# A change to a kernel

A Trainium2 kernel in Tile for eight cores. Each change is traced through the code before it is run; then its result is given, and at the end why.

## The inputs

From the reference program:

~~~python
kernel_name = 'mk_adaln_ffn_d1_seqx_r2_a36507'
~~~

The reference program's inputs, by name, type and shape, before any split over the cores:

~~~text
x: bfloat16 [4, 1024, 1024]
fside_BxSxS_0: bfloat16 [4, 1024, 1024]
cond_512: bfloat16 [4, 256]
L0_cond_w: bfloat16 [1024]
L0_cond_u: bfloat16 [1024]
L0_ffn_weight: bfloat16 [1024, 1024]
L0_ffn_bias: bfloat16 [1024]
~~~

## The kernel

This version passes the check below.

~~~python
from concourse import mybir, bass
from concourse.libnrt import PhysicalAddress, logical_to_physical_core_id, get_dma_mask_from_physical
from concourse.masks import make_identity
AF = mybir.ActivationFunctionType
OP = mybir.AluOpType
AX = mybir.AxisListType
ET = mybir.EngineType
BF = mybir.dt.bfloat16
F32 = mybir.dt.float32
CORES = ("core_a", "core_b", "hbm")
NB = 4
ORDER = """
Ta0 c1 cpe kca0 cw cs Tb0 c2 eka0 ce va0 kcb0 vb0 c3 ekb0 T1
wsg id0a0 v1 sl0 id0b0 sd0a0 wred kc1 X0 ekva0 c4 euk0 id10 ekvb0 wd X1
wpe0 sd0b0 c5 ek1 in00 wpe1 cu sd10 c7 xb02 ekm1 c6 wcp1 cde0 sn00 wcp0
eukve0 wbc in10 lne0 sn10 cdo0 rqe0 eukvo0 id01 lno0 euk1 id11 ekv1 rqo0 sd01 cne0
tabS cno0 sd11 xb10 in01 sig0 nmo0 in11 X2 xb00 nme0 sig1 a2a0 X3 sig2 sn01
xb01 T2 sig3 g10 eukvo1 g00 cde1 v2 cdo1 kc2 xb13 f0a0 tabE sn11 eukve1 aek2
f0b0 xb11 ek2 f1a0 o00 id02 lne1 snd00 sd02 f1b0 lno1 rqe1 o10 cne1 ekv2 rqo1
nme1 cno1 nmo1 sl2 T3 snd10 a2a1 id12 euk2 in02 eukve2 in12 sd12 v3 kc3 cde2
aek3 g01 cdo2 sn02 ek3 g11 f0a1 sn12 id03 lne2 id13 eukvo2 f0b1 lno2 rqe2 cne2
sd03 ekv3 rqo2 o01 cno2 nme2 sl3 snd01 f1a1 nmo2 f1b1 a2a2 euk3 sd13 in03 eukve3
o11 in13 snd11 cde3 sn03 cdo3 lne3 g02 sn13 lno3 g12 f0a2 rqo3 rqe3 cne3 eukvo3
nme3 f0b2 xb12 cno3 o02 snd02 nmo3 f1a2 a2a3 f1b2 xb03 o12 g03 snd12 g13 f0a3
f0b3 o0x3 o0y3 f1a3 snd0x3 snd0y3 f1b3 o1x3 o1y3 snd1x3 snd1y3
""".split()
GATE = 'VGGV'
WCOPY = 'S'
EKV_POOL = '123'
EUK = 'dass'
INJ_DVE = '23'
C4 = 'G'
WRED = 'S'
WSG = 'V'
E30 = 10686474581524.463
def input_shard_spec():
    return {
        "x": (None, CORES, None),
        "fside_BxSxS_0": (None, None, CORES),
        "L0_cond_w": (CORES,),
        "L0_cond_u": (CORES,),
        "L0_ffn_weight": (CORES, None),
    }
def kernel(tc, ins, outs):
    nc = tc.nc
    V, S, G, T, SP = nc.vector, nc.scalar, nc.gpsimd, nc.tensor, nc.sync
    x, kv, cond = ins["x"], ins["fside_BxSxS_0"], ins["cond_512"]
    w, u = ins["L0_cond_w"], ins["L0_cond_u"]
    wt, bias = ins["L0_ffn_weight"], ins["L0_ffn_bias"]
    out = outs[0]
    groups = [list(range(8))]
    with (
        tc.sbuf_pool(name="const", bufs=1) as cp,
        tc.sbuf_pool(name="work", bufs=2) as wp,
        tc.psum_pool(name="ptr", bufs=2) as ptr,
        tc.psum_pool(name="pu", bufs=2) as pu,
        tc.psum_pool(name="pf", bufs=2) as pf,
        tc.psum_pool(name="po", bufs=2) as po,
    ):
        wall = cp.tile([128, 8, 1024], BF, name="wall")
        arecv = [cp.tile([128, 8, 128], BF, name=f"arecv{b}") for b in range(NB)]
        pieces = [
            [(i * n, n) for i in range(1024 // n)] for n in (512, 512, 512, 256)
        ]
        orecv = [
            [cp.tile([128, 7, n], BF, name=f"orecv{b}_{lo}") for lo, n in pieces[b]] for b in range(NB)
        ]
        kload0 = [cp.tile([128, 4, 128], BF, name=f"kload0{h}") for h in range(2)]
        kload = [None] + [cp.tile([128, 8, 128], BF, name=f"kload{b}") for b in range(1, NB)]
        xrow = [cp.tile([128, 1024], BF, name=f"xrow{b}") for b in range(NB)]
        wsb = cp.tile([128, 1024], BF, name="wsb")
        condr = cp.tile([NB, 256], BF, name="condr")
        wu = cp.tile([128, 2], BF, name="wu")
        biasb = cp.tile([128, 1024], BF, name="biasb")
        def load_k0(h):
            SP.dma_start(out=kload0[h][:], in_=kv[0, h * 512 : (h + 1) * 512].rearrange("(p j) c -> p j c", j=4))
        def load_k(b):
            SP.dma_start(out=kload[b][:], in_=kv[b].rearrange("(p j) c -> p j c", j=8))
        with tc.manual_schedule(engines={ET.SP}):
            load_k0(0)
            SP.dma_start(out=condr[:], in_=cond[:, :])
            load_k0(1)
            SP.dma_start(out=wu[:, 0:1], in_=w[:].rearrange("(c o) -> c o", o=1))
            SP.dma_start(out=wu[:, 1:2], in_=u[:].rearrange("(c o) -> c o", o=1))
            load_k(1)
            SP.dma_start(out=wsb[:], in_=wt[:, :])
            for b in range(NB):
                SP.dma_start(out=xrow[b][:], in_=x[b])
            SP.dma_start(out=biasb[:], in_=bias[:].rearrange("(o f) -> o f", o=1).broadcast_to([128, 1024]))
            load_k(2)
            load_k(3)
        pid = SP.partition_id()
        ident = cp.tile([128, 128], BF, name="ident")
        make_identity(nc, ident[:])
        def small(name, n=NB, p=128):
            return cp.tile([p, n], F32, name=name)
        ones, sums, sdiag = small("ones", 128, NB), small("sums", 1, NB), small("sdiag", NB, NB)
        tf, dec, dec2, fac, lnfac, cap, lnf, lna = (small(n) for n in ("tf", "dec", "dec2", "fac", "lnfac", "cap", "lnf", "lna"))
        half1, slackb, uf, eu, kcap, ew, e1, tiny, thirty, lnhalf, asum, al2 = (
            small(n, 1) for n in ("half1", "slackb", "uf", "eu", "kcap", "ew", "e1", "tiny", "thirty", "lnhalf", "asum", "al2")
        )
        diag = [cp.tile([128, 128], BF, name=f"diag{b}") for b in range(NB)]
        sgn = cp.tile([128, 1024], BF, name="sgn")
        wdiag = cp.tile([128, 128], BF, name="wdiag")
        wmine = cp.tile([128, 1024], BF, name="wmine")
        sig = [cp.tile([128, 8, 128], BF, name=f"sig{b}") for b in range(NB)]
        dummy = cp.tile([128, 256], BF, name="dummy")
        xb = [[cp.tile([128, 512], F32, name=f"xb{b}{h}") for h in range(2)] for b in range(NB)]
        aek = {}
        for b in map(int, INJ_DVE):
            aek[b] = [cp.tile([128, 513], BF, name=f"aek{b}{e}") for e in range(2)]
            G.memset(aek[b][0][:, 512:513], 0.0)
            G.memset(aek[b][1][:, 0:1], 0.0)
        st = [dict() for _ in range(NB)]
        g = {}
        ops = {}
        with (
            tc.collective(
                replica_groups=groups,
                shared_outs=[wall[:]] + [t[:] for t in arecv] + [t[:] for ts in orecv for t in ts],
                sems=1 + NB + sum(len(p) for p in pieces) + 3,
            ) as cc,
            tc.manual_schedule(engines={ET.Activation, ET.PE, ET.DVE, ET.Pool, ET.SP}),
        ):
            sw, sa, so, loc = cc.sems[0], cc.sems[1 : 1 + NB], cc.sems[1 + NB : -3], cc.sems[-3:]
            sent = []
            def warm(n):
                ps = po.tile([128, 512], F32, name="pout")
                for _ in range(n):
                    T.matmul(ps[:, 0:256], dummy[:, 0:128], dummy[:], start=True, stop=True)
            def c1():
                V.tensor_reduce(sums[:], condr[:], AX.X, OP.add)
                V.tensor_scalar(sdiag[:], ident[0:NB, 0:NB], sums[:, 0:1], None, OP.mult)
            def cpe():
                g["pc"] = pu.tile([128, NB], F32, name="pc", tag="u")
                T.matmul(g["pc"][:], ones[:], sdiag[:], start=True, stop=True)
            def cw():
                S.activation(ew[:], wu[:, 0:1], AF.Exp)
                S.activation(e1[:], ew[:], AF.Exp, scale=-1.0, bias=lnhalf[:, 0:1])
            def c2():
                V.tensor_scalar(tf[:], g["pc"][:], -1.0, 80.0, OP.mult, OP.min)
            def ce():
                S.activation(tf[:], tf[:], AF.Exp)
            def c3():
                V.tensor_scalar(tf[:], tf[:], 1.0, None, OP.add)
                V.reciprocal(tf[:], tf[:])
                V.tensor_scalar(dec[:], tf[:], 1.0, e1[:, 0:1], OP.add, OP.mult)
                V.tensor_scalar(diag[0][:], ident[:], dec[:, 0:1], None, OP.mult)
                V.tensor_tensor(dec2[:], dec[:], dec[:], OP.mult)
            def cs():
                V.tensor_copy(uf[:], wu[:, 1:2])
                V.tensor_scalar(slackb[:], uf[:], -1.0, 30.0, OP.mult, OP.add)
                V.tensor_scalar(kcap[:], slackb[:], 30.0, 88.0, OP.max, OP.min)
            def cu():
                S.activation(eu[:], uf[:], AF.Exp)
            def c4():
                eng = G if C4 == "G" else V
                eng.tensor_scalar(fac[:], tf[:], 0.2, 0.8, OP.mult, OP.add)
                eng.tensor_scalar(cap[:], fac[:], 1e8, None, OP.mult)
                for b in range(1, NB):
                    eng.tensor_scalar(diag[b][:], ident[:], dec[:, b : b + 1], None, OP.mult)
            def c7():
                S.activation(lnf[:], tf[:], AF.Ln, scale=0.5, bias=half1[:, 0:1])
            def c6():
                V.tensor_scalar(lna[:], lnf[:], ew[:, 0:1], None, OP.subtract)
            def c5():
                S.activation(lnfac[:], fac[:], AF.Ln)
            def wred():
                if WRED == "S":
                    S.activation(wmine[:], wsb[:], AF.Abs, accum_out=asum[:, 0:1])
                else:
                    V.tensor_reduce(asum[:], wsb[:], AX.X, OP.add, apply_absolute_value=True)
            def wsg():
                (G if WSG == "G" else V).tensor_scalar(sgn[:], wsb[:], 0.0, 0.5, OP.is_ge, OP.subtract)
            def wd():
                V.tensor_scalar(al2[:], asum[:], 2.0 / 1024.0, None, OP.mult)
                V.tensor_scalar(wdiag[:], ident[:], al2[:, 0:1], None, OP.mult)
            def wpe(h):
                g[h] = po.tile([128, 512], F32, name="pout")
                for i in range(4):
                    cb = h * 4 + i
                    T.matmul(g[h][:, i * 128 : (i + 1) * 128], sgn[:, cb * 128 : (cb + 1) * 128], wdiag[:], start=True, stop=True)
            def wcp(h):
                cols = slice(h * 512, (h + 1) * 512)
                if WCOPY == "S":
                    S.activation(wmine[:, cols], g[h][:], AF.Copy)
                else:
                    V.tensor_copy(wmine[:, cols], g[h][:])
            def wbc():
                inc = cc.remote_dma_broadcast_einops(wall[:], wmine[:], remote_sem=sw, repeat="R p f -> S p R f")
                cc.wait_inc(sw, inc, acquire=[wall[:]])
            def sig_t(b):
                pt = ptr.tile([128, 8, 128], BF, name="pt")
                for j in range(8):
                    T.transpose(pt[:, j, :], xrow[b][:, j * 128 : (j + 1) * 128], ident[:])
                st[b]["sigt"] = pt
            def sigmoid(b):
                S.activation(sig[b][:], st[b]["sigt"][:], AF.Sigmoid)
            def interleave(t):
                return t.rearrange("c e (p j) -> c e j p", j=2)
            def t0(h):
                pt = st[0][f"pt{h}"] = ptr.tile([128, 2, 2, 128], BF, name="pt")
                for j in range(4):
                    T.transpose(pt[:, j % 2, j // 2, :], kload0[h][:, j, :], ident[:])
            def kc0(h):
                kc = st[0][f"kc{h}"] = cp.tile([128, 2, 256], BF, name=f"kc0{h}")
                V.tensor_scalar(interleave(kc[:]), st[0][f"pt{h}"][:], 30.0, None, OP.min)
            def v0(h):
                if h == 0:
                    st[0]["v"] = wp.tile([128, 2, 512], BF, name="v", bufs=3)
                S.activation(interleave(st[0]["v"][:, :, 256 * h : 256 * h + 256]), st[0][f"pt{h}"][:], AF.Copy)
            def ek0(h):
                ek = st[0][f"ek{h}"] = cp.tile([128, 2, 256], BF, name=f"ek0{h}")
                S.activation(ek[:], st[0][f"kc{h}"][:], AF.Exp)
            def ekv0(h):
                if h == 0:
                    st[0]["ekv"] = wp.tile([128, 2, 512], BF, name="ekv")
                cols = slice(256 * h, 256 * h + 256)
                V.tensor_tensor(st[0]["ekv"][:, :, cols], st[0][f"ek{h}"][:], st[0]["v"][:, :, cols], OP.mult)
            def id00(h):
                ea, eb = st[0]["ek0"], st[0].get("ek1")
                up = st[0][f"ud0{h}"] = pu.tile([128, 512], F32, name="up", tag="u")
                cur = ea if h == 0 else eb
                T.matmul(up[:, 0:256], ident[:], cur[:, 0, :], start=True, stop=False)
                if h == 1:
                    T.matmul(up[:, 0:1], diag[0][:], ea[:, 1, 255:256], start=False, stop=False)
                T.matmul(up[:, 1:256], diag[0][:], cur[:, 1, 0:255], start=False, stop=True)
            def sd00(h):
                a2 = dec2[:, 0:1].broadcast_to([128, 256])
                if h == 0:
                    st[0]["rd0"] = wp.tile([128, 512], BF, name="rd0")
                res = st[0]["rd0"]
                cols = slice(256 * h, 256 * h + 256)
                V.tensor_tensor_scan(
                    res[:, cols], a2, st[0][f"ud0{h}"][:, 0:256], 0.0 if h == 0 else res[:, 255:256], OP.mult, OP.add
                )
            def id10():
                ea, eb = st[0]["ek0"], st[0]["ek1"]
                up = st[0]["ud1"] = pu.tile([128, 512], F32, name="up", tag="u")
                T.matmul(up[:, 0:256], ident[:], ea[:, 1, :], start=True, stop=False)
                T.matmul(up[:, 256:512], ident[:], eb[:, 1, :], start=False, stop=False)
                T.matmul(up[:, 0:255], diag[0][:], ea[:, 0, 1:256], start=False, stop=False)
                T.matmul(up[:, 255:511], diag[0][:], eb[:, 0, :], start=False, stop=True)
            def front_t(b):
                pt = ptr.tile([128, 2, 4, 128], BF, name="pt")
                for j in range(8):
                    T.transpose(pt[:, j % 2, j // 2, :], kload[b][:, j, :], ident[:])
                st[b]["pt"] = pt
            def front_v(b):
                v = wp.tile([128, 2, 512], BF, name="v", bufs=3)
                S.activation(v[:].rearrange("c e (p j) -> c e j p", j=4), st[b]["pt"][:], AF.Copy)
                st[b]["v"] = v
            def front_kc(b):
                st[b]["kc"] = wp.tile([128, 2, 512], BF, name="kc")
                V.tensor_scalar(st[b]["kc"][:], st[b]["v"][:], kcap[:, 0:1] if EUK[b] == "a" else 30.0, None, OP.min)
            def front_ek(b):
                st[b]["ek"] = st[b]["E"] = wp.tile([128, 2, 512], BF, name="E")
                S.activation(st[b]["ek"][:], st[b]["kc"][:], AF.Exp)
            def front_ekm(b):
                st[b]["ek"] = wp.tile([128, 2, 512], BF, name="ekm", bufs=1)
                V.tensor_scalar(st[b]["ek"][:], st[b]["E"][:], E30, None, OP.min)
            def front_aek(b):
                S.activation(aek[b][0][:, 0:512], st[b]["kc"][:, 0, :], AF.Exp, bias=lna[:, b : b + 1])
                S.activation(aek[b][1][:, 1:513], st[b]["kc"][:, 1, :], AF.Exp, bias=lna[:, b : b + 1])
            def front_ekv(b):
                st[b]["ekv"] = wp.tile([128, 2, 512], BF, name="ekv")
                eng = G if str(b) in EKV_POOL else V
                eng.tensor_tensor(st[b]["ekv"][:], st[b]["ek"][:], st[b]["v"][:], OP.mult)
            def front_sl(b):
                st[b]["sl"] = wp.tile([128, 2, 512], F32, name="slack", bufs=1)
                if EUK[b] == "d":
                    V.tensor_scalar(st[b]["sl"][:], st[b]["v"][:], uf[:, 0:1], 30.0, OP.add, OP.min)
                else:
                    S.activation(st[b]["sl"][:], st[b]["v"][:], AF.Relu, scale=-1.0, bias=slackb[:, 0:1])
            def front_euk(b):
                st[b]["euk"] = wp.tile([128, 2, 512], BF, name="euk")
                if EUK[b] == "a":
                    V.tensor_scalar(st[b]["euk"][:], st[b]["E"][:], eu[:, 0:1], E30, OP.mult, OP.min)
                elif EUK[b] == "d":
                    S.activation(st[b]["euk"][:], st[b]["sl"][:], AF.Exp)
                else:
                    S.activation(st[b]["euk"][:], st[b]["sl"][:], AF.Exp, scale=-1.0, bias=thirty[:, 0:1])
            def front_eukv(b, e):
                st[b][f"eukv{e}"] = wp.tile([128, 512], BF, name=f"eukv{e}")
                G.tensor_tensor(st[b][f"eukv{e}"][:], st[b]["euk"][:, e, :], st[b]["v"][:, e, :], OP.mult)
            SRC = {"d": "ek", "n": "ekv"}
            def inject(b, nm, back):
                if b == 0 and nm == "d":
                    return id10()
                d, src = diag[b][:], st[b][SRC[nm]]
                if nm == "d" and b in aek:
                    up = st[b][f"u{nm}{back}"] = wp.tile([128, 512], BF, name=f"ub{back}")
                    if back:
                        V.tensor_tensor(up[:], src[:, 1, :], aek[b][0][:, 1:513], OP.add)
                    else:
                        V.tensor_tensor(up[:], src[:, 0, :], aek[b][1][:, 0:512], OP.add)
                    return
                up = pu.tile([128, 512], F32, name="up", tag="u")
                if not back:
                    T.matmul(up[:], ident[:], src[:, 0, :], start=True, stop=False)
                    T.matmul(up[:, 1:512], d, src[:, 1, 0:511], start=False, stop=True)
                else:
                    T.matmul(up[:], ident[:], src[:, 1, :], start=True, stop=False)
                    T.matmul(up[:, 0:511], d, src[:, 0, 1:512], start=False, stop=True)
                st[b][f"u{nm}{back}"] = up
            def scan(b, nm, back):
                a2 = dec2[:, b : b + 1].broadcast_to([128, 512])
                up = st[b][f"u{nm}{back}"]
                res = wp.tile([128, 512], BF, name=f"r{nm}{back}")
                if not back:
                    V.tensor_tensor_scan(res[:], a2, up[:], 0.0, OP.mult, OP.add)
                else:
                    V.tensor_tensor_scan(res[:, ::-1], a2, up[:, ::-1], 0.0, OP.mult, OP.add)
                st[b][f"r{nm}{back}"] = res
            def combine(b, nm, e):
                d = diag[b][:]
                ctr = st[b]["euk"][:, e, :] if nm == "d" else st[b][f"eukv{e}"][:]
                fe, bo = st[b][f"r{nm}0"], st[b][f"r{nm}1"]
                ps = pf.tile([128, 512], F32, name="ps", tag="f")
                T.matmul(ps[:], ident[:], ctr, start=True, stop=False)
                T.matmul(ps[:], d if e else ident[:], fe[:], start=False, stop=False)
                T.matmul(ps[:], ident[:] if e else d, bo[:], start=False, stop=True)
                st[b][f"c{nm}{e}"] = ps
            def ln(b, e):
                st[b][f"ln{e}"] = wp.tile([128, 512], F32, name=f"ln{e}", bufs=1)
                S.activation(st[b][f"ln{e}"][:], st[b][f"cd{e}"][:], AF.Ln, bias=tiny[:, 0:1])
            def rq(b, e):
                st[b][f"rq{e}"] = wp.tile([128, 512], BF, name=f"rq{e}")
                S.activation(st[b][f"rq{e}"][:], st[b][f"ln{e}"][:], AF.Exp, scale=-1.0, bias=lnfac[:, b : b + 1])
            def num(b, e):
                if "at" not in st[b]:
                    st[b]["at"] = wp.tile([128, 8, 128], BF, name="at")
                atv = st[b]["at"][:].rearrange("c s q -> c (s q)").rearrange("c (m e) -> c e m", e=2)
                V.scalar_tensor_tensor(atv[:, e, :], st[b][f"rq{e}"][:], cap[:, b : b + 1], st[b][f"cn{e}"][:], OP.min, OP.mult)
            def a2a(b):
                inc = cc.remote_dma_broadcast_einops(arecv[b][:], st[b]["at"][:], remote_sem=sa[b], rearrange="R p S q -> S p R q")
                cc.wait_inc(sa[b], inc, acquire=[arecv[b][:]])
            def xbias(b, h):
                cols = slice(h * 512, (h + 1) * 512)
                G.tensor_tensor(xb[b][h][:], xrow[b][:, cols], biasb[:, cols], OP.add)
            def gate(b, h):
                st[b][f"am{h}"] = wp.tile([128, 4, 128], BF, name=f"am{h}")
                blk = slice(4 * h, 4 * h + 4)
                eng = V if GATE[b] == "V" else G
                eng.tensor_tensor(st[b][f"am{h}"][:], arecv[b][:, blk, :], sig[b][:, blk, :], OP.mult)
            def ffn(b, h, part):
                if part == 0:
                    st[b][f"po{h}"] = po.tile([128, 512], F32, name="pout")
                for r in range(4 * part, 4 * part + 4):
                    T.matmul(
                        st[b][f"po{h}"][:],
                        st[b][f"am{part}"][:, r % 4, :],
                        wall[:, 4 * h : 4 * h + 4, r * 128 : (r + 1) * 128],
                        start=r == 0,
                        stop=r == 7,
                    )
            def ffn_out(b, i):
                lo, n = pieces[b][i]
                h, c = lo // 512, lo % 512
                ob = st[b][f"ob{i}"] = cp.tile([128, n], BF, name=f"ob{b}_{i}")
                V.tensor_tensor(ob[:], st[b][f"po{h}"][:, c : c + n], xb[b][h][:, c : c + n], OP.add)
            def send(b, i):
                lo, n = pieces[b][i]
                k = len(sent)
                sem, ob, dst_t = so[sum(len(p) for p in pieces[:b]) + i], st[b][f"ob{i}"], orecv[b][i]
                for arm in tc.SwitchCoreId([ET.Pool], n=128):
                    rank = arm.logical % 8
                    base = arm.logical - rank
                    node = arm.node_id_4
                    if rank == 0:
                        inc = 0
                        for r in range(1, 8):
                            src = logical_to_physical_core_id(base + r, node)
                            inc += bin(get_dma_mask_from_physical(src, arm.pa.phys)).count("1")
                        cc.wait_entry_barrier(synchronizes=[])
                        cc.wait_inc(sem, inc, acquire=[dst_t[:]])
                    else:
                        dst = PhysicalAddress.from_phys(logical_to_physical_core_id(base, node), node_id=node)
                        mask = get_dma_mask_from_physical(arm.pa.phys, dst.phys)
                        if k >= 3:
                            settle(k - 3, mask)
                        cc.remote_dma(
                            dst_t[:, rank - 1, :],
                            ob[:],
                            remote_sem=sem,
                            pid=dst.pnc,
                            routing_id=dst.rid,
                            dma_engine_mask=mask,
                            local_sem=loc[k % 3],
                        )
                sent.append(ob)
                ov = out[b].rearrange("(r q) o -> q r o", q=128)[:, :, lo : lo + n]
                with tc.If(pid == 0):
                    SP.dma_start(out=ov[:, 0, :], in_=ob[:])
                    SP.dma_start(out=ov[:, 1:8, :], in_=dst_t[:])
            def settle(k, mask):
                cc.wait_inc(loc[k % 3], bin(mask).count("1"), block_collective=True)
            def settle_all():
                for arm in tc.SwitchCoreId([ET.Pool], n=128):
                    rank = arm.logical % 8
                    if rank:
                        dst = PhysicalAddress.from_phys(
                            logical_to_physical_core_id(arm.logical - rank, arm.node_id_4), node_id=arm.node_id_4
                        )
                        mask = get_dma_mask_from_physical(arm.pa.phys, dst.phys)
                        for k in range(len(sent) - 3, len(sent)):
                            settle(k, mask)
            for f in (c1, cpe, cw, c2, ce, c3, cs, cu, c4, c5, c6, c7, wred, wsg, wd, wbc):
                ops[f.__name__] = f
            ops["tabS"] = lambda: S.preload_act_table_set("sigmoid_and_others")
            ops["tabE"] = lambda: S.preload_act_table_set("natural_log_exp_and_others")
            def add(name, f, *args):
                ops[name] = lambda: f(*args)
            for h in range(2):
                add(f"wpe{h}", wpe, h)
                add(f"wcp{h}", wcp, h)
                for nm, f in (("T", t0), ("kc", kc0), ("v", v0), ("ek", ek0), ("ekv", ekv0), ("id0", id00), ("sd0", sd00)):
                    add(f"{nm}{'ab'[h]}0", f, h)
            for b in range(NB):
                for nm, f in (
                    ("T", front_t), ("v", front_v), ("kc", front_kc), ("ek", front_ek), ("ekv", front_ekv),
                    ("ekm", front_ekm), ("aek", front_aek), ("sl", front_sl), ("euk", front_euk), ("X", sig_t), ("sig", sigmoid), ("a2a", a2a),
                ):
                    add(f"{nm}{b}", f, b)
                for h in range(2):
                    e = "eo"[h]
                    for nm in "dn":
                        add(f"i{nm}{h}{b}", inject, b, nm, h)
                        add(f"s{nm}{h}{b}", scan, b, nm, h)
                        add(f"c{nm}{e}{b}", combine, b, nm, h)
                    for nm, f in (("eukv", front_eukv), ("ln", ln), ("rq", rq), ("nm", num)):
                        add(f"{nm}{e}{b}", f, b, h)
                    for nm, f in (("g", gate), ("xb", xbias)):
                        add(f"{nm}{h}{b}", f, b, h)
                    names = (f"{h}",) if b < 3 else (f"{h}x", f"{h}y")
                    for q, nm in enumerate(names):
                        add(f"o{nm}{b}", ffn_out, b, len(names) * h + q)
                        add(f"snd{nm}{b}", send, b, len(names) * h + q)
                    add(f"f{h}a{b}", ffn, b, h, 0)
                    add(f"f{h}b{b}", ffn, b, h, 1)
            S.preload_act_table_set("natural_log_exp_and_others")
            V.memset(dummy[:], 0.0)
            V.memset(lnhalf[:], -0.6931471805599453)
            V.memset(tiny[:], 1e-19)
            V.memset(half1[:], 0.5)
            V.memset(thirty[:], 30.0)
            V.memset(ones[:], 1.0)
            warm(14)
            for name in ORDER:
                ops[name]()
            settle_all()
~~~

## The check

Each version is built for the chip and then run in the instruction-level simulator with its race detector on. The run must end, and the outputs must be finite and agree with the reference within bounds. A version can fail by a data race, a semaphore race, a deadlock, NaN or inf, wrong values, a read of memory that it has not written, or a refusal by the build. The simulator fills memory that was never written with NaN and refuses most reads of bytes that still belong to an earlier tile. Tile gives a tile its slot at its first write; tiles of one tag take their slots in the order in which the code first writes them, while other ready work may be reordered; a deadlock over slots is found when the kernel is built.

## Change 1, to the kernel above

~~~diff
--- before.py
+++ after.py
@@ -446,6 +446,16 @@
             V.memset(thirty[:], 30.0)
             V.memset(ones[:], 1.0)
             warm(14)
+            ps = po.tile([128, 512], F32, name="pout")
+            for _ in range(4):
+                for q in (0, 64):
+                    T.matmul(ps[q:q+64, 0:256], dummy[:, q:q+64], dummy[:], start=True, stop=True)
+            T.matmul(ps[:, 0:256], dummy[:, 0:128], dummy[:], start=True, stop=True)
+            for _ in range(2):
+              for r in (0, 64):
+                for q in (0, 64):
+                    T.matmul(ps[q:q+64, r:r+256], dummy[r:r+64, q:q+64], dummy[r:r+64, :], start=True, stop=True)
+            T.matmul(ps[:, 0:256], dummy[:, 0:128], dummy[:], start=True, stop=True)
             for name in ORDER:
                 ops[name]()
             settle_all()
~~~

### Trace

1. The diff has one hunk, after `warm(14)` and before the `ORDER` loop. It takes a new `po` tile under name `pout` (128 x 512 fp32, 2048 bytes, one bank). It then issues eight 64-column matmuls (K=128), one full matmul, eight 64x64 matmuls over row halves and column halves, and one full matmul. Operands are `dummy` and `ps`; no semaphore is named.

2. Are the read bytes written? `V.memset(dummy[:], 0.0)` fills [128, 256] bf16 before `warm(14)`. The new reads are `dummy[:, q:q+64]`, `dummy[r:r+64, q:q+64]` and `dummy[r:r+64, :]`, with r and q in {0, 64}. All lie inside that memset, and the dependency is the one that `warm` already carries.

3. Are shapes and bounds legal? For r=64 the output columns are 64 to 319, inside 512 and inside one bank. Each matmul streams N=256, under 512. Output partitions start at 0 or 64, and input partitions at 0 or 64 for both operands, so the tile positions are (0,0), (0,64), (64,0) and (64,64). For K=64, M=64 these match the start partitions, and contraction lengths agree (64 and 64). Nothing there is refused.

4. Does the extra `pout` tile block a slot? `po` has two buffers. `warm` takes the first, the new `ps` the second, `wpe0` then reuses the first and `wpe1` the second. The new tile is accessed only by PE, ahead of `wpe0` in PE's stream, so its release depends on nothing later. Banks total 2+2+2+2 = 8, unchanged. No cycle forms.

5. First loop, first trip: q=0 writes `ps[0:64, 0:256]`, q=64 writes `ps[64:128, 0:256]`. Both use all 128 rows. They are different column tiles in disjoint quadrants (0-1 against 2-3) of the bank, which is permitted at the same time. On trips 2 to 4 the same column tile rewrites the same quadrants from the same row span. The array stage is shared, and matmuls complete in program order, so this part closes. The full matmul that follows spans every row and column group, so it overlaps all the tiles before it.

6. Second loop, first trip, in issue order:
   (r=0,q=0) writes partitions 0-63, columns 0-255, from rows 0-63.
   (0,64) writes partitions 64-127, columns 0-255, from rows 0-63.
   (64,0) writes partitions 0-63, columns 64-319, from rows 64-127.
   (64,64) writes partitions 64-127, columns 64-319, from rows 64-127.
   Can (64,0) be in flight with (0,0)? They use disjoint sub-arrays, and the Trainium skill's TensorE page says matmuls on distinct tiles run concurrently, starting about 4 ns apart. With N=256 each streams for at least about 107 ns, far longer than the about 4 ns between starts.

7. Both write quadrants 0-1 of the same bank, and columns 64-255 are even the same bytes. The Trainium skill's PSUM page says that different row tiles may not access one bank at the same time, that software must synchronise them, and that two such writes into one bank x quadrant raise the collision error. Does in-order completion close it? It orders the ends of the matmuls, not the cycles in which both write. Does Tile add a wait? Tile gives two TensorE instructions queue order only, and that is insufficient across row tiles. No full-array matmul stands between r=0 and r=64; the full one comes only after both trips.

8. The pair (0,64) and (64,64) repeats this in quadrants 2-3. At the trip boundary, (0,0) of trip 2 meets (64,0) of trip 1 in quadrants 0-1, again from another row tile.

9. Values: `ps` is never read, and every product is zero from a zeroed `dummy`. `start=True` affects only this bank's bits, and `wpe` begins each column group with `start=True`. Wrong values cannot arise here by data flow; the fault is the conflicting access itself.

10. Ranking: space, bounds, slots and initialisation close. The row-tile conflict within one bank is on PE's fixed order, hence on every schedule, and comes early in the run. The column-tile loop alone would be safe. The forecast is a PSUM bank conflict reported among TensorE writes from different row tiles; the remaining doubt is whether the detector models two writes of one engine this way.

Verdict before the run: it fails with a data race (chance of passing: 17 in 100).

### Result

The version failed with a data race.

~~~text
concourse.bass_interp.WorkerRaceCondition: Worker process crashed during simulation: 1 (exit code 1), 2 (exit code 1), 3 (exit code 1), 4 (exit code 1), 5 (exit code 1), 6 (exit code 1), 7 (exit code 1), 8 (exit code 1)
Worker 1 raised bass_rust.PsumBankConflict: PSUM bank conflict (core 0): PE WRITE(pout_242) and the earlier PE WRITE(pout_242) both use PSUM bank 7, partitions 0-31, and nothing orders them: the earlier instruction is PE instruction #48 and engine PE is only synchronized with PE instructions through #0. PSUM collision: two Tensor Engine matmuls from different row tiles (stationary operands at SBUF partitions 0 and 64, tiling mode 64x64) write the same PSUM bank quadrant (partitions 0-63 and 0-63) without ordering. The PE array runs different row tiles of one tiling mode concurrently; on trn2 t [cut]
Prior Instruction I-252 :  PE Matmult out=[dt.float32@pout_242_set:[[512, 64], [1, 256]]] in=[dt.bfloat16@dummy_198_set:[[256, 64], [1, 256]], dt.bfloat16@dummy_198_set:[[256, 64], [1, 64]]] start_tensor_calc=True stop_tensor_calc=True tile_size=(64, 64) tile_position=(0, 0) ldweights=False  layer=timed_kernel
Current Instruction I-254 :  PE Matmult out=[dt.float32@pout_242_set+64:[[512, 64], [1, 256]]] in=[dt.bfloat16@dummy_198_set+16384:[[256, 64], [1, 256]], dt.bfloat16@dummy_198_set+16384:[[256, 64], [1, 64]]] start_tensor_calc=True stop_tensor_calc=True tile_size=(64, 64) tile_position=(64, 0) ldweights=False  layer=timed_kernel
Prior Instruction Traceback:
File "kernel.py", line 457, in kernel
T.matmul(ps[q:q+64, r:r+256], dummy[r:r+64, q:q+64], dummy[r:r+64, :], start=True, stop=True)
~~~

## Trying a fix

Steps 6 and 7 found this fault: I-252 is tile (0, 0), I-254 is tile (64, 0), and both write bank 7 of `pout_242`; step 8's pairs share it. The repair gives each row tile its own bank, keeping every tiled matmul. The message is cut.

~~~diff
--- before.py
+++ after.py
@@ -452,8 +452,9 @@
                     T.matmul(ps[q:q+64, 0:256], dummy[:, q:q+64], dummy[:], start=True, stop=True)
             T.matmul(ps[:, 0:256], dummy[:, 0:128], dummy[:], start=True, stop=True)
+            low = po.tile([128, 512], F32, name="pout")
             for _ in range(2):
               for r in (0, 64):
                 for q in (0, 64):
-                    T.matmul(ps[q:q+64, r:r+256], dummy[r:r+64, q:q+64], dummy[r:r+64, :], start=True, stop=True)
+                    T.matmul((low if r else ps)[q:q+64, r:r+256], dummy[r:r+64, q:q+64], dummy[r:r+64, :], start=True, stop=True)
             T.matmul(ps[:, 0:256], dummy[:, 0:128], dummy[:], start=True, stop=True)
             for name in ORDER:
~~~

Row tile 0 writes only `ps` and row tile 64 only `low`; both are live, so they lie in different banks, at trip boundaries too. `low` takes the slot that `warm` leaves in `po`, so eight banks still suffice, and only earlier PE work holds back its release. The remaining risk is the passage between full-array and 64x64 matmuls in one bank, of which the failed run covered only the entry. It weighs little. Chance of passing: 91 in 100.

The patched version passed the check.

The run confirms that a bank for each row tile removes the conflict, at trip boundaries as well, and that the simulator accepts the passages between full-array and 64x64 matmuls; the patched version was not run on a chip. The patch cures the fault. All eight 64x64 matmuls and their column offsets stay; given up is only that both row tiles write one tile. `low` could equally be taken next to `ps`.

## Why change 1 failed

The deciding rule, stated by the Trainium skill's PSUM page and by the message, is that different row tiles of one tiling mode run concurrently and may not write one bank quadrant unordered. Before the change, the operands of every `T.matmul` and `T.transpose` started at partition 0, so no second row tile existed.

A chip would be harmed: the same page measured error 1004 at 4 or more fp32 columns per matmul, and these write 256. Any wrong data would fall in `ps`, which nothing reads, but the run ends with the error.

The trace in hindsight. The forecast was right, and steps 6 and 7 decided it. The result settles step 10's doubt: the detector does model two writes of one engine from different row tiles. The column-tile loop of step 5 stands unchanged in the patched version, which passes, in line with that step. Step 8's further pairs were not reached as first failures.

To carry over. When matmuls of one tiling mode are cut into row tiles (operands starting at different partitions), check that no two row tiles write one PSUM bank quadrant without a wait between them; a bank for each row tile, as in the patch, is the plain way. Shifting columns inside one bank, or PE program order, does not separate them.
